# A change to a kernel

A Trainium2 kernel in raw Bass for eight cores. Each change is traced through the code before it is run; then its result is given, and at the end why.

## The inputs

From the reference program:

~~~python
kernel_name = 'mk_adaln_d1_jaxref_2048_6e315a'
~~~

The reference program's inputs, by name, type and shape, before any split over the cores:

~~~text
L0_attn_x: float32 [8, 2048, 2048]
L0_attn_Wq: float32 [2048, 2048]
L0_attn_Wk: float32 [2048, 2048]
L0_attn_Wv: float32 [2048, 2048]
L0_attn_Wo: float32 [2048, 2048]
L0_ffn_router_weight: float32 [8, 2048]
L0_ffn_gate_up_proj: float32 [8, 2816, 2048]
L0_ffn_down_proj: float32 [8, 2048, 1408]
L0_ffn_sh_gate_w: float32 [5632, 2048]
L0_ffn_sh_up_w: float32 [5632, 2048]
L0_ffn_sh_down_w: float32 [2048, 5632]
L0_ffn_shared_gate_w: float32 [1, 2048]
L0_c: float32 [8, 2048]
L0_wmod: float32 [2048, 12288]
~~~

## The kernel

This version passes the check below. Parts that the changes do not touch are left out, as marked.

~~~python
import contextlib
import numpy as np
import concourse.bass as bass
import concourse.mybir as mybir
from concourse.bass_utils import run_bass_kernel_spmd
F32 = mybir.dt.float32
F16 = mybir.dt.float16
I32 = mybir.dt.int32
I8 = mybir.dt.int8
AF = mybir.ActivationFunctionType
ALU = mybir.AluOpType
AX = mybir.AxisListType.X
KC = 16
S = 2048
D = 2048
EPS = 1e-5
DENOM = float(np.sqrt(np.float32(2048.0)) / np.float32(2048.0))
NE = 8
IM = 11
NQ = 4
NBANK = 8
RING_PANELS = ((3, 1), (3, 2))
RING_ATT = 5
RING_FFN = 7
NYST = 6
NPREV = 4
NFB = 14
NT = 16
SIZES = (4,) * 8 + (2,) * 4 + (1,) * 3
NSL = len(SIZES)
BASE = tuple(128 * sum(SIZES[:s]) for s in range(NSL))
ROWS = 128 * sum(SIZES)
NROWT = sum(SIZES)
MODC = {0: "sa", 1: "ca", 2: "ga", 3: "sb", 4: "cb", 5: "gb"}
MODF = (1, 2, 4, 5, 7, 8, 10, 11)
COLOF = {"sa": 0, "ca": 16, "sb": 32, "cb": 48}
SEMS = (
    "cons_in", "c_in", "cf_in", "smask_in", "rtsg_in", "siluc_ok", "silucb_ok",
    "group_done", "w_used", "mrow_ok", "modcol_ok", "gate_ok",
    "ln_stat", "ln_aggr", "rs_ok", "ln_rec", "xn_ok", "t1_ok", "hsc_ok",
    "k_ok", "kv_ok", "scan_ok", "vhat_ok", "wog_ok", "x1_ok", "t2_ok",
    "route", "sig_ok", "e2_ok", "gidx_ok",
    "sil_ok", "hid_ok", "ts_ok", "ssil_ok", "shid_ok", "y_ok", "yd_ok", "dw_in",
    "r_ok", "rsum_ok", "gated_ok", "base_ok", "ftmp_ok", "fin_ok", "eps_ok",
    "vv_ok", "mod_used",
)
def gate_or_up(q, n):
    return ("G", q, n // 2, "gu"[n % 2], (0, 1, 2, 3))
def program():
    p = []
    for q in range(8):
        p += [("LN", 2 * q), ("LN", 2 * q + 1), ("T1", q)]
        if q % 2 == 1:
            p += [("MOD", q // 2), ("COL", q // 2)]
    p += [("HSC",)]
    for f in range(16):
        for c in range(4):
            p += [("QKV", f, c)]
            if c == 0 and f - 1 in MODF and MODC[(4 + MODF.index(f - 1)) // 2] in COLOF:
                p += [("COL", 4 + MODF.index(f - 1))]
        if f in MODF:
            p += [("MOD", 4 + MODF.index(f))]
        if f >= 12:
            p += [("WOLD", 2 * (f - 12)), ("WOLD", 2 * (f - 12) + 1)]
    p += [("WOLD", n) for n in range(8, 16)]
    for t in range(4):
        p += [("WO", t, (0, 1))]
    for t in range(4):
        p += [("WO", t, (2, 3)), ("LN", 16 + t)]
    for t in range(4, 16):
        if t % 2 == 0:
            p += [("T2", t // 2 - 2)]
        p += [("WO", t, (0, 1, 2, 3)), ("LN", 16 + t)]
    p += [("T2", 6)]
    p += [("FFN",)]
# ... lines 76 to 90 left out
    for n, s in enumerate(order):
        nxt = order[n + 1] if n + 1 < NSL else None
        more = [("TS", nxt, t) for t in range(SIZES[nxt])] if nxt is not None else []
        for i in range(IM):
            slots += [("SG", s, i)]
            if i == 1 and nxt is not None:
                slots += [("GA", nxt, t) for t in range(min(2, SIZES[nxt]))]
        if nxt is not None:
            slots += more[:2]
        for pn in range(4):
            slots += [("SD", s, pn)]
            if pn == 0 and len(more) > 2:
                slots += [("GA", nxt, t) for t in range(2, len(more))]
            if pn == 2:
# ... lines 105 to 141 left out
def cover(steps):
    out = list(steps)
    for st in steps:
        if st[0] == "SG" and st[2] == 0:
            i = out.index(st)
            last = max((j for j in range(i) if out[j][0] == "TS" and out[j][1] == st[1]),
                       default=None)
            if last is not None and not any(x[0] in "GD" for x in out[last:i]):
                j = next((j for j in range(i, len(out)) if out[j][0] in "GD"), None)
                if j is not None:
                    out.insert(i, out.pop(j))
    return out
def spread(a, cost, b, time):
    suma, sumb = sum(map(cost, a)), sum(map(time, b))
    out, ia, done, at = [], 0, 0.0, 0.0
    for x in b:
        while ia < len(a) and done * sumb <= at * suma:
            done += cost(a[ia])
            out.append(a[ia])
            ia += 1
        out.append(x)
        at += time(x)
    return out + a[ia:]
def finals():
    return [(t, pn) for pn in range(4) for t in range(NT)]
# ... lines 167 to 169 left out
        self.place, self.turn, self.before = [], [], []
# ... lines 171 to 182 left out
                self.group(("mod", fs, 0), sem, by)
                self.group(("mod", fs, 1), sem, by)
# ... lines 185 to 252 left out
    def group(self, key, sem, by=1):
        self.count[sem] = self.count.get(sem, 0) + by
        self.g[key] = len(self.freed)
        self.freed.append((sem, self.count[sem]))
        self.last = len(self.freed)
    def use(self):
        self.wused += 1
        return "w_used", self.wused
    def weights(self, key, source, sem, value):
        n = self.load[key] = len(self.used)
        slot = self.next % self.ring
        self.next += 1
        self.place.append(slot)
        self.before.append(self.last_in.get(slot))
        self.turn.append(1 if self.before[n] is None else self.turn[self.before[n]] + 1)
        self.last_in[slot] = n
        self.used.append((sem, value))
        self.source.append(source)
R_COPY = 1
R_TOP = 17
R_RANK = R_TOP + 13
R_SLOT = 13
R_SLOTS = R_RANK + R_SLOT * NSL
R_TOK = R_SLOTS + 14
R_ALL = R_TOK + 4
def _build():
# ... lines 279 to 285 left out
    def dram(name, shape, dtype, kind="ExternalInput"):
        return nc.dram_tensor(name, shape, dtype, kind=kind).ap()
    X = dram("X", [S, D], F32)
    CC = dram("CC", [128, 16], F32)
    CONSTS = dram("CONSTS", [128, 384], F16)
    CF = dram("CF", [128, 42], F32)
    SMASK = dram("SMASK", [128, 128], F32)
    IOTA = dram("IOTA", [128, 144], F16)
    WQKV = dram("WQKV", [16, 3, 128, 2048], F32)
    WO = dram("WO", [16, 128, 2048], F32)
    WMOD = dram("WMOD", [12, 8, 128, 2048], F32)
    GUP = dram("GUP", [NE * 22 * 128, 2048], F32)
    DWA = dram("DWA", [NE * 8 * 128, 2048], F32)
    DWB = dram("DWB", [NE * 4 * 128, 1536], F32)
    SHGU = dram("SHGU", [88, 128, 2048], F32)
    SHD = dram("SHD", [4, 4, 128, 11, 512], F32)
    RTSG = dram("RTSG", [128, 144], F32)
    OUT = dram("OUT", [S, D], F32, "ExternalOutput")
    X1 = dram("X1", [S, D], F32, "Internal")
    H2N = dram("H2N", [S, D], F16, "Internal")
    Y = dram("Y", [ROWS, D], F16, "Internal")
    SH = dram("SH", [S, D], F16, "Internal")
    def sbuf(name, shape, dtype):
        return nc.alloc_sbuf_tensor(name, shape, dtype).ap()
    ra = sbuf("ra", [128, 104448], I8)
    rb = [sbuf("rb0", [128, 32768], I8), sbuf("rb1", [128, 32768], I8)]
    s1 = sbuf("s1", [128, 4096], I8)
    wring = sbuf("wring", [128, RING_FFN * 4096], I8)
    late = wring[:, RING_ATT * 4096:RING_FFN * 4096]
    gab = sbuf("gab", [128, 4096], I8)
    gb16 = sbuf("gb16", [128, 2048], F16)
    def carve(region, off, dtype, *shape):
        n = int(np.prod(shape)) * (2 if dtype == F16 else 4)
        ap = region[:, off:off + n].bitcast(dtype)
        if len(shape) == 2:
            ap = ap.rearrange("p (a b) -> p a b", b=shape[-1])
        if len(shape) == 3:
            ap = ap.rearrange("p (a b c) -> p a b c", b=shape[1], c=shape[2])
        return ap
    xt = [carve(rb[0], 8192 * i, F32, 2048) for i in range(4)]
    xn = [carve(late, 4096 * i, F16, 2048) for i in range(2)]
    silucb = carve(s1, 0, F16, KC, 128)
    mrow = carve(ra, 98304, F16, 1024)
    h1 = carve(ra, 0, F16, KC, 2048)
    kst = [carve(ra, 100352 + 1024 * i, F16, 512) for i in range(2)]
    kv = [carve(late, 2048 * i, F32, 512) for i in range(2)]
    kvt = [carve(late, 4096 + 2048 * i, F32, 512) for i in range(2)]
    mring = [carve(ra, 65536 + 4096 * i, F16, 2, 1024) for i in range(8)]
    vh = [carve(rb[i], 0, F16, KC, 1024) for i in range(2)]
    wo_t = [carve(ra, 65536, F16, KC, 512), carve(ra, 81920, F16, KC, 512),
            carve(ra, 0, F16, KC, 512), carve(ra, 16384, F16, KC, 512)]
    x1t = [carve(ra, 32768 + 8192 * i, F32, 2048) for i in range(4)]
    xn2 = [carve(late, 0, F16, 2048), carve(late, 4096, F16, 2048),
           carve(ra, 98304, F16, 2048), carve(s1, 0, F16, 2048)]
    ga16 = carve(gab, 0, F16, 2048)
    h2 = vh
    hid = carve(ra, 0, F16, IM, 2048)
    xg = carve(ra, 45056, F16, KC, 512)
    stag = [carve(ra, 61440 + 4096 * i, F16, 2048) for i in range(2)]
    hids = carve(ra, 69632, F16, IM, 512)
    yst = [carve(ra, 80896 + 1024 * i, F16, 512) for i in range(NYST)]
    sgt = [carve(ra, 87040 + 1024 * i, F16, 512) for i in range(4)]
    ssgt = [carve(ra, 91136 + 1024 * i, F16, 512) for i in range(2)]
    dw = carve(ra, 93184, F16, IM, 512)
    dr = [carve(wring, 12288 * i, F16, IM, 512) for i in range(2)]
    prev = [carve(s1, 1024 * i, F16, 512) for i in range(NPREV)]
    rt = ra[:, 69632:80896]
    lgt = carve(rt, 0, F32, NT, 9)
    rA = carve(rt, 1024, F32, NT, 8)
# ... lines 355 to 373 left out
    hif = carve(rt, 8576, F16, 2 * NT)
    ohl = carve(ra, 45056, F16, 2 * NT, 128)
    ohh = carve(ra, 53248, F16, 2 * NT, NROWT)
    idg = carve(gab, 0, I32, NSL, 22)
    ida = carve(gab, 1408, I32, NSL, 8)
# ... lines 379 to 384 left out
    rtsg = carve(gab, 2816, F16, 144)
    ya = [carve(ra, 45056 + 4096 * i, F16, 2048) for i in range(2)]
    yb = [carve(ra, 53248 + 4096 * i, F16, 2048) for i in range(2)]
    sht = [carve(ra, 61440 + 4096 * i, F16, 2048) for i in range(2)]
    x1h = [carve(ra, 69632 + 4096 * i, F32, 1024) for i in range(2)]
    gated = carve(s1, 0, F32, 1024)
    fbuf = [carve(ra, 45056 + 2048 * i, F32, 512) for i in range(NFB)]
    ftmp = [carve(ra, 45056 + 2048 * (NFB + i), F32, 512) for i in range(2)]
    cons = sbuf("cons", [128, 384], F16)
    ident, ones1, tri = cons[:, 0:128], cons[:, 128:256], cons[:, 256:384]
    cf = sbuf("cf", [128, 42], F32)
    idxw = cf[:, 0:8]
    bgu, bda, bdb = cf[:, 8:30], cf[:, 30:38], cf[:, 38:42]
    craw = sbuf("c_raw", [128, 16], F32)
    siluc = sbuf("silu_c", [128, 16], F16)
    modv = sbuf("modv", [128, 64], F32)
    stats = sbuf("stats", [128, 24], F32)
    mv = sbuf("mv", [128, 2], F32)
    rs = sbuf("rs", [128, 1], F32)
    rr = sbuf("rr", [128, 1], F32)
    eps = sbuf("eps", [128, 1], F32)
    ps = [stack.enter_context(nc.psum_tensor(f"ps{i}", [128, 512], F32)).ap()
          for i in range(NBANK)]
    sem = {n: stack.enter_context(nc.semaphore(n)) for n in SEMS}
    def sems(name, n):
        return [stack.enter_context(nc.semaphore(f"{name}{i}")) for i in range(n)]
    mod_in = sems("mod_in", 8)
    slot_in = sems("slot_in", RING_FFN)
    wo_in = sems("wo_in", 4)
    xt_in = sems("xt_in", 4)
    xr_in = sems("xr_in", 4)
    x1_sent = sems("x1_sent", 4)
    h2n_sent = sems("h2n_sent", 4)
    stag_in = sems("stag_in", 2)
    yst_sent = sems("yst_sent", NYST)
    dr_in = sems("dr_in", 2)
    prev_in = sems("prev_in", NPREV)
    yg_in = sems("yg_in", 2)
    sht_in = sems("sht_in", 2)
    x1h_in = sems("x1h_in", 2)
    base_sent = sems("base_sent", 2)
    fb_in = sems("fb_in", NFB)
    fb_sent = sems("fb_sent", NFB)
    def bank(key):
        return ps[pl.g[key] % NBANK]
    def bank16(key):
        return bank(key).bitcast(F16)
    def done(key):
        return pl.g[key] + 1
    def slot(n):
        s = pl.place[n]
        return wring[:, s * 4096:(s + 1) * 4096].bitcast(F16)
    def slot3(n, k, c):
        return slot(n)[:, 0:k * c].rearrange("p (k c) -> p k c", c=c)
    def vtile(t):
        return vh[t // 8], (t % 8) * 128
    LAST_QKV = done(("q", 15, 3))
    LAST_WO = done(("wo", 15, 3))
    LAST_SD = done(("sd", order[-1], 3, SIZES[order[-1]] - 1))
    LAST_TS = done(("ts", order[-1], SIZES[order[-1]] - 1, 1))
    N_Y = len(pl.y)
    def ysent(y):
        return yst_sent[y % NYST], 16 * (y // NYST + 1)
    def pe_program():
        pe = nc.tensor
        def wait_bank(key):
            g = pl.g[key]
            if g >= NBANK:
                name, value = pl.freed[g - NBANK]
                pe.wait_ge(sem[name], value)
        def wait_load(key):
            n = pl.load[key]
            pe.wait_ge(slot_in[pl.place[n]], 16 * pl.turn[n])
            return n
        def mod(fs):
            row = MODC[fs // 2] in COLOF
            a, b = bank(("mod", fs, 0)), bank(("mod", fs, 1))
            if row:
                a, b = a[0:1, :], b[0:1, :]
            else:
                pe.wait_ge(sem["silucb_ok"], 1)
            wait_bank(("mod", fs, 0))
            wait_bank(("mod", fs, 1))
            for kk in range(8):
                if fs < 4:
                    w = slot3(wait_load(("mod", fs, kk)), 2, 1024)
                else:
                    pe.wait_ge(mod_in[kk], 16 * (fs - 3))
                    w = mring[kk]
                for j in range(2):
                    k = 2 * kk + j
                    lhs = siluc[:, k:k + 1] if row else silucb[:, k, :]
                    ma = pe.matmul(a, lhs, w[:, j, 0:512], start=(k == 0), stop=(k == KC - 1))
                    mb = pe.matmul(b, lhs, w[:, j, 512:1024], start=(k == 0), stop=(k == KC - 1))
                if kk < 7:
                    mb.then_inc(sem["w_used" if fs < 4 else "mod_used"], 1)
            ma.then_inc(sem["group_done"], 1)
            mb.then_inc(sem["group_done"], 1)
        def col(fs):
            wait_bank(("col", fs))
            pe.wait_ge(sem["mrow_ok"], mrow_no[fs])
            for j in range(8):
                m = pe.matmul(bank(("col", fs))[:, j:j + 1], mrow[0:1, j * 128:(j + 1) * 128],
                              ones1[0:1, 0:1], start=True, stop=True)
            m.then_inc(sem["group_done"], 1)
        def t1(p):
            pe.wait_ge(sem["xn_ok"], 2 * p + 2)
            for b in range(4):
                wait_bank(("t1", p, b))
                for kk in range(4):
                    for j in range(2):
                        k = 4 * b + kk
                        m = pe.transpose(
                            bank16(("t1", p, b))[:, kk * 256 + j * 128:kk * 256 + (j + 1) * 128],
                            xn[j][:, k * 128:(k + 1) * 128], ident)
                m.then_inc(sem["group_done"], 1)
        def qkv(f, c):
            for w in "kvq":
                n = wait_load((w, f))
                wait_bank((w, f, c))
                for k in range(KC):
                    if f == 0 and c == 0 and w == "k":
                        pe.wait_ge(sem["hsc_ok"], k + 1)
                    m = pe.matmul(bank((w, f, c)), slot3(n, KC, 128)[:, k, :],
                                  h1[:, k, c * 512:(c + 1) * 512],
                                  start=(k == 0), stop=(k == KC - 1))
                m.then_inc(sem["group_done"], 1)
        def wo(t, pns):
            v, c0 = vtile(t)
            pe.wait_ge(sem["vhat_ok"], 64)
            for pn in pns:
                pe.wait_ge(wo_in[pn], 64)
                wait_bank(("wo", t, pn))
                for k in range(KC):
                    m = pe.matmul(bank(("wo", t, pn)), v[:, k, c0:c0 + 128], wo_t[pn][:, k, :],
                                  start=(k == 0), stop=(k == KC - 1))
                m.then_inc(sem["group_done"], 1)
        def t2(p):
            pe.wait_ge(sem["xn_ok"], 16 + 2 * p + 2)
            for b in range(4):
                wait_bank(("t2", p, b))
                for kk in range(4):
                    for j in range(2):
                        k = 4 * b + kk
                        m = pe.transpose(
                            bank16(("t2", p, b))[:, kk * 256 + j * 128:kk * 256 + (j + 1) * 128],
                            xn2[(2 * p + j) % 4][:, k * 128:(k + 1) * 128], ident)
                m.then_inc(sem["group_done"], 1)
        def router():
            pe.wait_ge(sem["t2_ok"], 128)
            pe.wait_ge(sem["rtsg_in"], 16)
            wait_bank("rt")
            for t in range(NT):
                v, c0 = vtile(t)
                for k in range(KC):
                    m = pe.matmul(bank("rt")[:, t * 16:t * 16 + 9], v[:, k, c0:c0 + 128],
                                  rtsg[:, k * 9:(k + 1) * 9], start=(k == 0),
                                  stop=(k == KC - 1))
            m.then_inc(sem["group_done"], 1)
        def prefix():
            wait_bank("pfx")
            pe.wait_ge(sem["route"], R_TOP)
            flat = rMh.rearrange("p a b -> p (a b)")
            pe.matmul(bank("pfx")[:, 0:128], tri, flat, start=True, stop=True)
            pe.matmul(bank("pfx")[:, 128:256], ones1, flat, start=True,
                      stop=True).then_inc(sem["group_done"], 1)
        def tokens():
            wait_bank("tk")
            pe.wait_ge(sem["route"], R_TOK)
            for j in range(2 * NT):
                m = pe.matmul(bank("tk")[:, 0:NROWT], ohl[:, j, :], ohh[:, j, :],
                              start=(j == 0), stop=(j == 2 * NT - 1))
            m.then_inc(sem["group_done"], 1)
        def gate_up(q, i, w, cs):
            n = wait_load((w, q, i))
            for c in cs:
                if q == 0 and i == 0:
                    pe.wait_ge(sem["t2_ok"], 32 * (c + 1))
                wait_bank((w, q, i, c))
                v = h2[c // 2]
                for k in range(KC):
                    m = pe.matmul(bank((w, q, i, c)), slot3(n, KC, 128)[:, k, :],
                                  v[:, k, (c % 2) * 512:(c % 2 + 1) * 512],
                                  start=(k == 0), stop=(k == KC - 1))
                m.then_inc(sem["group_done"], 1)
        def slot_tr(s, t):
            m = pl.tileno[s, t]
            pe.wait_ge(stag_in[m % 2], 16 * (m // 2 + 1))
            for b in range(2):
                wait_bank(("ts", s, t, b))
                for kk in range(8):
                    k = 8 * b + kk
                    x = pe.transpose(bank16(("ts", s, t, b))[:, kk * 128:(kk + 1) * 128],
                                     stag[m % 2][:, k * 128:(k + 1) * 128], ident)
                x.then_inc(sem["group_done"], 1)
        def slot_gate_up(s, i):
            wd = SIZES[s] * 128
            pe.wait_ge(sem["ts_ok"], KC * (pl.tileno[s, SIZES[s] - 1] + 1))
            for w in ("sg", "su"):
                n = wait_load((w, s, i))
                wait_bank((w, s, i))
                for k in range(KC):
                    m = pe.matmul(bank((w, s, i))[:, 0:wd], slot3(n, KC, 128)[:, k, :],
                                  xg[:, k, 0:wd], start=(k == 0), stop=(k == KC - 1))
                m.then_inc(sem["group_done"], 1)
        def slot_down(s, pn):
            pe.wait_ge(sem["shid_ok"], IM * (pl.slotno[s] + 1))
            n = [wait_load(("sd", s, pn, kg)) for kg in range(3)]
            for t in range(SIZES[s]):
                wait_bank(("sd", s, pn, t))
                for k in range(IM):
                    m = pe.matmul(bank(("sd", s, pn, t)), hids[:, k, t * 128:(t + 1) * 128],
                                  slot(n[k // 4])[:, (k % 4) * 512:(k % 4 + 1) * 512],
                                  start=(k == 0), stop=(k == IM - 1))
                m.then_inc(sem["group_done"], 1)
        def shared_down(q, pn):
# ... lines 601 to 604 left out
            else:
                w = dw
                pe.wait_ge(sem["dw_in"], 48 * (4 * q + pn + 1 - (2 if (q, pn) == (3, 3) else 0)))
            for t in range(NT):
                wait_bank(("d", q, pn, t))
# ... lines 610 to 612 left out
                m.then_inc(sem["group_done"], 1)
# ... lines 614 to 649 left out
    def act_program():
        act = nc.scalar
        nrow = [0]
        def ln(t):
            act.wait_ge(sem["ln_aggr"], t + 1)
            act.activation(rs, mv[:, 1:2], AF.Sqrt, bias=eps).then_inc(sem["rs_ok"], 1)
        def mod(fs):
            if MODC[fs // 2] not in COLOF:
                return
            if nrow[0]:
                act.wait_ge(sem["modcol_ok"], nrow[0])
            nrow[0] += 1
            for h in range(2):
                act.wait_ge(sem["group_done"], done(("mod", fs, h)))
                act.copy(mrow[0:1, h * 512:(h + 1) * 512],
                         bank(("mod", fs, h))[0:1, :]).then_inc(sem["mrow_ok"], 1)
        def t1(p):
            for b in range(4):
                act.wait_ge(sem["group_done"], done(("t1", p, b)))
                act.copy(h1[:, 4 * b:4 * b + 4, p * 256:(p + 1) * 256],
                         bank16(("t1", p, b)).rearrange("p (k c) -> p k c", c=256)).then_inc(
                             sem["t1_ok"], 1)
        def qkv(f, c):
            n = f * 4 + c
            act.wait_ge(sem["group_done"], done(("k", f, c)))
            if n >= 2:
                act.wait_ge(sem["kv_ok"], n - 1)
            act.copy(kst[n % 2], bank(("k", f, c))).then_inc(sem["k_ok"], 1)
        def t2(p):
            v, c0 = vh[p // 4], (p % 4) * 256
            act.wait_ge(sem["modcol_ok"], 8)
            for k in range(KC):
                b = k // 4
                if k % 4 == 0:
                    act.wait_ge(sem["group_done"], done(("t2", p, b)))
                act.activation(v[:, k, c0:c0 + 256],
                               bank16(("t2", p, b))[:, (k % 4) * 256:(k % 4 + 1) * 256],
                               AF.Identity,
                               bias=modv[:, COLOF["sb"] + k:COLOF["sb"] + k + 1],
                               scale=modv[:, COLOF["cb"] + k:COLOF["cb"] + k + 1]).then_inc(
                                   sem["t2_ok"], 1)
        def top():
            act.wait_ge(sem["route"], R_COPY)
            act.activation(sig, lgt[:, :, 8], AF.Sigmoid).then_inc(sem["sig_ok"], 1)
            act.wait_ge(sem["route"], 13)
            act.activation(v16[4], v16[3], AF.Exp).then_inc(sem["e2_ok"], 1)
        def gate(q, i, cs):
            for c in cs:
                n = (q * IM + i) * 4 + c
                act.wait_ge(sem["group_done"], done(("g", q, i, c)))
                if n >= 4:
                    act.wait_ge(sem["hid_ok"], n - 3)
                act.activation(sgt[c], bank(("g", q, i, c)), AF.Silu).then_inc(sem["sil_ok"], 1)
        def slot_gate_up(s, i):
            n = pl.slotno[s] * IM + i
            wd = SIZES[s] * 128
            act.wait_ge(sem["group_done"], done(("sg", s, i)))
            if n >= 2:
                act.wait_ge(sem["shid_ok"], n - 1)
            act.activation(ssgt[n % 2][:, 0:wd], bank(("sg", s, i))[:, 0:wd],
                           AF.Silu).then_inc(sem["ssil_ok"], 1)
        def wait_yst(y):
            if y >= NYST:
                act.wait_ge(*ysent(y - NYST))
        def slot_down(s, pn):
            for t in range(SIZES[s]):
                y = pl.y["sd", s, pn, t]
                act.wait_ge(sem["group_done"], done(("sd", s, pn, t)))
                wait_yst(y)
                act.copy(yst[y % NYST], bank(("sd", s, pn, t))).then_inc(sem["y_ok"], 1)
        def shared_down(pn):
            for t in range(NT):
                y = pl.y["d", 0, pn, t]
                act.wait_ge(sem["group_done"], done(("d", 0, pn, t)))
                wait_yst(y)
                act.activation(yst[y % NYST], bank(("d", 0, pn, t)), AF.Copy,
                               scale=sig[:, t:t + 1]).then_inc(sem["y_ok"], 1)
# ... lines 727 to 729 left out
        for st in prog:
            kind, a = st[0], st[1:]
            if kind == "LN":
                ln(*a)
            elif kind == "MOD":
                mod(*a)
            elif kind == "T1":
                t1(*a)
            elif kind == "QKV":
                qkv(*a)
            elif kind == "T2":
                t2(*a)
            elif kind == "R" and a[0] == "top":
                top()
            elif kind == "G" and a[2] == "g":
                gate(a[0], a[1], a[3])
            elif kind == "SG":
                slot_gate_up(*a)
            elif kind == "SD":
                slot_down(*a)
            elif kind == "D" and a[0] == 0:
                shared_down(a[1])
    def dve_program():
        dve = nc.vector
        rn = [0]
        gates = [0]
        nh = [0]
        def ln(t):
            src, n = (xt[t % 4], t) if t < 16 else (x1t[t % 4], t - 16)
            if t < 16:
                dve.wait_ge(xt_in[t % 4], 16 * (t // 4 + 1))
            else:
                dve.wait_ge(sem["x1_ok"], x1_no[n])
            if t:
                dve.wait_ge(sem["ln_aggr"], t)
            for j in range(4):
                m = dve.bn_stats(stats[:, 6 * j:6 * j + 6], src[:, 512 * j:512 * (j + 1)])
            m.then_inc(sem["ln_stat"], 1)
            dve.wait_ge(sem["ln_stat"], t + 1)
            if t:
                dve.wait_ge(sem["xn_ok"], t)
            dve.bn_aggr(mv, stats).then_inc(sem["ln_aggr"], 1)
            dve.wait_ge(sem["rs_ok"], t + 1)
            dve.reciprocal(rr, rs).then_inc(sem["ln_rec"], 1)
            dve.wait_ge(sem["ln_rec"], t + 1)
            if t < 16:
                dst = xn[t % 2]
                if t >= 2:
                    dve.wait_ge(sem["group_done"], done(("t1", t // 2 - 1, 3)))
            else:
                dst = xn2[n % 4]
                if n >= 4:
                    dve.wait_ge(sem["group_done"], done(("t2", n // 2 - 2, 3)))
                    dve.wait_ge(h2n_sent[n % 4], 16 * (n // 4))
            dve.tensor_scalar(dst, src, mv[:, 0:1], rr, op0=ALU.subtract,
                              op1=ALU.mult).then_inc(sem["xn_ok"], 1)
        def mod(fs):
            if MODC[fs // 2] in COLOF:
                return
            dst = ga16 if MODC[fs // 2] == "ga" else gb16
            for h in range(2):
                o = (fs % 2) * 1024 + h * 512
                g = dst[:, o:o + 512]
                b = bank(("mod", fs, h))
                dve.wait_ge(sem["group_done"], done(("mod", fs, h)))
                dve.tensor_scalar(g, b, 0.0, 2.0, op0=ALU.is_ge, op1=ALU.mult).then_inc(
                    sem["gate_ok"], 1)
                dve.wait_ge(sem["gate_ok"], gates[0] + 1)
                dve.scalar_tensor_tensor(b, g, -1.0, b, op0=ALU.add, op1=ALU.mult).then_inc(
                    sem["gate_ok"], 1)
                dve.wait_ge(sem["gate_ok"], gates[0] + 2)
                dve.tensor_single_scalar(b, b, 0.25, ALU.max).then_inc(sem["gate_ok"], 1)
                dve.wait_ge(sem["gate_ok"], gates[0] + 3)
                dve.scalar_tensor_tensor(g, g, -1.0, b, op0=ALU.add, op1=ALU.mult).then_inc(
                    sem["gate_ok"], 1)
                gates[0] += 4
        def col(fs):
            v = MODC[fs // 2]
            c0 = COLOF[v] + 8 * (fs % 2)
            dve.wait_ge(sem["group_done"], done(("col", fs)))
            dve.tensor_single_scalar(modv[:, c0:c0 + 8], bank(("col", fs))[:, 0:8],
                                     1.0 if v in ("ca", "cb") else 0.0, ALU.add).then_inc(
                                         sem["modcol_ok"], 1)
        def hscale():
            dve.wait_ge(sem["t1_ok"], 32)
            dve.wait_ge(sem["modcol_ok"], 4)
            for k in range(KC):
                dve.tensor_scalar(h1[:, k, :], h1[:, k, :],
                                  modv[:, COLOF["ca"] + k:COLOF["ca"] + k + 1],
                                  modv[:, COLOF["sa"] + k:COLOF["sa"] + k + 1],
                                  op0=ALU.mult, op1=ALU.add).then_inc(sem["hsc_ok"], 1)
        def qkv(f, c):
            n = f * 4 + c
            dve.wait_ge(sem["k_ok"], n + 1)
            dve.wait_ge(sem["group_done"], done(("v", f, c)))
            if n >= 2:
                dve.wait_ge(sem["scan_ok"], n - 1)
            dve.tensor_mul(kv[n % 2], kst[n % 2], bank(("v", f, c))).then_inc(sem["kv_ok"], 1)
            dve.wait_ge(sem["kv_ok"], n + 1)
            if n >= 2:
                dve.wait_ge(sem["vhat_ok"], n - 1)
            if n:
                dve.wait_ge(sem["scan_ok"], n)
            start = kvt[(n - 1) % 2][:, 511:512] if c else 0.0
            dve.tensor_tensor_scan(kvt[n % 2], kv[n % 2],
                                   ones1[:, 0:1].broadcast_to([128, 512]), start,
                                   op0=ALU.add, op1=ALU.mult).then_inc(sem["scan_ok"], 1)
            dve.wait_ge(sem["scan_ok"], n + 1)
            dve.wait_ge(sem["group_done"], done(("q", f, c)))
            dve.scalar_tensor_tensor(vh[c // 2][:, f, (c % 2) * 512:(c % 2 + 1) * 512],
                                     bank(("q", f, c)), DENOM, kvt[n % 2], op0=ALU.mult,
                                     op1=ALU.mult).then_inc(sem["vhat_ok"], 1)
        def wo(t, pns):
            for pn in pns:
# ... lines 844 to 846 left out
                dve.wait_ge(sem["group_done"], done(("wo", t, pn)))
# ... lines 848 to 850 left out
                dve.wait_ge(xr_in[t % 4], 16 * (t // 4 + 1))
                dve.tensor_tensor(x1t[t % 4][:, cols], b, x1t[t % 4][:, cols],
                                  op=ALU.add).then_inc(sem["x1_ok"], 1)
            x1_no[t] = nh[0]
        def seq(inst):
            inst.then_inc(sem["route"], 1)
            rn[0] += 1
            dve.wait_ge(sem["route"], rn[0])
        def wide(v):
            return v.unsqueeze(2).broadcast_to([128, NT, 8])
        def wide8(v):
            return v.unsqueeze(1).broadcast_to([128, NT, 8])
# ... lines 863 to 865 left out
            dve.wait_ge(sem["group_done"], done("rt"))
            dve.wait_ge(sem["group_done"], done(("t2", 7, 3)))
# ... lines 868 to 889 left out
            dve.wait_ge(sem["group_done"], done("pfx"))
# ... lines 891 to 932 left out
        def pos():
# ... lines 934 to 956 left out
            seq(dve.tensor_scalar(exs, exs, -1.0, 8.0, op0=ALU.mult, op1=ALU.add))
            def ids(dst, n, base):
                e = exs.unsqueeze(2).broadcast_to([128, NSL, n])
                b = base.unsqueeze(1).broadcast_to([128, NSL, n])
                seq(dve.scalar_tensor_tensor(dst, e, 128.0 * n, b, op0=ALU.mult, op1=ALU.add))
# ... lines 962 to 964 left out
        def slot_tokens():
            dve.wait_ge(sem["group_done"], done("tk"))
            dve.tensor_copy(gidx, bank("tk")[:, 0:NROWT]).then_inc(sem["gidx_ok"], 1)
        def gated_up(q, i, cs):
            if q == 0 and i == 8:
                for j in range(4):
                    dve.wait_ge(x1_sent[j], 64)
            for c in cs:
                n = (q * IM + i) * 4 + c
                dve.wait_ge(sem["sil_ok"], n + 1)
                dve.wait_ge(sem["group_done"], done(("u", q, i, c)))
                dve.tensor_mul(hid[:, i, c * 512:(c + 1) * 512], sgt[c],
                               bank(("u", q, i, c))).then_inc(sem["hid_ok"], 1)
        def slot_tr(s, t):
            for k in range(KC):
                if k % 8 == 0:
                    dve.wait_ge(sem["group_done"], done(("ts", s, t, k // 8)))
                dve.tensor_scalar(xg[:, k, t * 128:(t + 1) * 128],
                                  bank16(("ts", s, t, k // 8))[:, (k % 8) * 128:(k % 8 + 1) * 128],
                                  modv[:, COLOF["cb"] + k:COLOF["cb"] + k + 1],
                                  modv[:, COLOF["sb"] + k:COLOF["sb"] + k + 1],
                                  op0=ALU.mult, op1=ALU.add).then_inc(sem["ts_ok"], 1)
        def slot_gate_up(s, i):
            n = pl.slotno[s] * IM + i
            wd = SIZES[s] * 128
            dve.wait_ge(sem["ssil_ok"], n + 1)
            dve.wait_ge(sem["group_done"], done(("su", s, i)))
            dve.tensor_mul(hids[:, i, 0:wd], ssgt[n % 2][:, 0:wd],
                           bank(("su", s, i))[:, 0:wd]).then_inc(sem["shid_ok"], 1)
        def shared_more(q, pn):
            for t in range(NT):
                y = pl.y["d", q, pn, t]
                n = ((q - 1) * 4 + pn) * NT + t
                dve.wait_ge(sem["group_done"], done(("d", q, pn, t)))
                dve.wait_ge(prev_in[n % NPREV], 16 * (n // NPREV + 1))
                dve.wait_ge(*ysent(y - NYST))
                dve.scalar_tensor_tensor(yst[y % NYST], bank(("d", q, pn, t)), sig[:, t:t + 1],
                                         prev[n % NPREV], op0=ALU.mult, op1=ALU.add).then_inc(
                                             sem["yd_ok"], 1)
# ... lines 1004 to 1034 left out
                dve.wait_ge(sem["group_done"], done(("d", 3, pn, t)))
# ... lines 1036 to 1043 left out
        dve.memset(eps, EPS).then_inc(sem["eps_ok"], 1)
        dve.wait_ge(sem["siluc_ok"], 1)
        dve.tensor_copy(silucb, siluc.unsqueeze(2).broadcast_to([128, KC, 128])).then_inc(
            sem["silucb_ok"], 1)
        dve.wait_ge(sem["cons_in"], 16)
        dve.wait_ge(sem["cf_in"], 16)
        for st in prog:
            kind, a = st[0], st[1:]
            if kind == "LN":
                ln(*a)
            elif kind == "MOD":
                mod(*a)
            elif kind == "COL":
                col(*a)
            elif kind == "HSC":
                hscale()
            elif kind == "QKV":
                qkv(*a)
            elif kind == "WO":
                wo(*a)
            elif kind == "R":
                {"top": top, "rank": rank, "slot": greedy, "pos": pos}[a[0]](*a[1:])
            elif kind == "G" and a[2] == "u":
                gated_up(a[0], a[1], a[3])
            elif kind == "TK":
                slot_tokens()
            elif kind == "TS":
                slot_tr(*a)
            elif kind == "SG":
                slot_gate_up(*a)
            elif kind == "B":
                base(*a)
            elif kind == "D" and a[0] in (1, 2):
                shared_more(*a)
            elif kind == "D" and a[0] == 3:
                finish(a[1])
    def pool_program():
        gp = nc.gpsimd
        def column(ids):
            return bass.IndirectOffsetOnAxis(ap=ids, axis=0)
        def load(key):
# ... lines 1085 to 1088 left out
            elif pl.place[n] == RING_ATT:
                gp.wait_ge(sem["group_done"], done(("t2", 7, 3)))
                for i in range(4):
                    gp.wait_ge(h2n_sent[i], 64)
                gp.dma_start(rtsg, RTSG).then_inc(sem["rtsg_in"], 16)
            src = pl.source[n]
            what = src[0]
            dst = slot(n)
            into = slot_in[pl.place[n]]
            if what == "WMOD":
                gp.dma_start(dst, WMOD[src[1], src[2]]).then_inc(into, 16)
            elif what == "QKV":
                gp.dma_start(dst, WQKV[src[1], src[2]]).then_inc(into, 16)
            elif what == "SHGU":
                gp.dma_start(dst, SHGU[src[1]]).then_inc(into, 16)
            elif what == "GU":
                s, j = src[1:]
                gp.indirect_dma_start(dst, None, GUP, column(idg[:, s, j:j + 1]),
                                      bounds_check=gup_end,
                                      oob_is_err=False).then_inc(
                    into, 16)
            elif src[3] < 2:
                s, pn, kg = src[1:]
                gp.indirect_dma_start(dst, None, DWA,
                                      column(ida[:, s, 2 * pn + kg:2 * pn + kg + 1]),
                                      bounds_check=dwa_end, oob_is_err=False).then_inc(
# ... lines 1115 to 1121 left out
        def mod_load(fs, kk):
            if fs > 4 and kk < 7:
                gp.wait_ge(sem["mod_used"], 7 * (fs - 5) + kk + 1)
            elif fs > 4:
                gp.wait_ge(sem["group_done"], done(("mod", fs - 1, 1)))
            gp.dma_start(mring[kk], WMOD[fs, kk].rearrange(
                "p (j c) -> p j c", c=1024)).then_inc(mod_in[kk], 16)
        def wo_load(n):
            pn, kg = n // 4, n % 4
            if n == 0:
                gp.wait_ge(sem["group_done"], done(("mod", 11, 1)))
            if n == 8:
                gp.wait_ge(sem["group_done"], LAST_QKV)
            gp.dma_start(wo_t[pn][:, 4 * kg:4 * kg + 4, :],
                         WO[n].rearrange("p (k c) -> p k c", c=512)).then_inc(wo_in[pn], 16)
        def gather(s, t):
            m = pl.tileno[s, t]
            row = BASE[s] // 128 + t
            if m == 0:
                gp.wait_ge(sem["route"], R_ALL)
                gp.wait_ge(sem["gidx_ok"], 1)
                for j in range(4):
                    gp.wait_ge(x1_sent[j], 64)
            if m >= 2:
                gp.wait_ge(sem["group_done"], done(("ts", *tiles[m - 2], 1)))
            gp.indirect_dma_start(stag[m % 2], None, H2N, column(gidx[:, row:row + 1])).then_inc(
                stag_in[m % 2], 16)
        def down_load(q, pn):
            if (q, pn) in RING_PANELS:
                dst, into = dr[pn - 1], dr_in[pn - 1]
                gp.wait_ge(sem["group_done"], done(("u", 3, IM - 1, 3)))
            else:
                dst, into = dw, sem["dw_in"]
                if (q, pn) == (3, 3):
                    gp.wait_ge(sem["group_done"], done(("d", 3, 0, NT - 1)))
                elif q or pn:
                    gp.wait_ge(sem["group_done"], done(("d", q - (pn == 0), (pn - 1) % 4, NT - 1)))
            for k0, k1 in ((0, 4), (4, 8), (8, IM)):
                gp.dma_start(dst[:, k0:k1, :], SHD[q, pn][:, k0:k1, :]).then_inc(into, 16)
        def y_gather(t):
            if t == 0:
                gp.wait_ge(sem["group_done"], LAST_SD)
                for y in range(N_Y - NYST, N_Y):
                    gp.wait_ge(*ysent(y))
            if t >= 2:
                gp.wait_ge(sem["rsum_ok"], t - 1)
            gp.indirect_dma_start(ya[t % 2], None, Y, column(posi[:, 0, t:t + 1])).then_inc(
                yg_in[t % 2], 16)
            gp.indirect_dma_start(yb[t % 2], None, Y, column(posi[:, 1, t:t + 1])).then_inc(
                yg_in[t % 2], 16)
# ... lines 1172 to 1175 left out
        for st in prog:
            kind, a = st[0], st[1:]
            if kind == "MOD":
                for kk in range(8):
                    if a[0] < 4:
                        load(("mod", a[0], kk))
                    else:
                        mod_load(a[0], kk)
            elif kind == "QKV":
                if a[1] == 0:
                    for w in "kvq":
# ... lines 1187 to 1192 left out
            elif kind == "GA":
                gather(*a)
            elif kind == "SG":
                load(("sg", *a))
                load(("su", *a))
            elif kind == "SD":
                for kg in range(3):
                    load(("sd", *a, kg))
            elif kind == "DL":
                down_load(*a)
            elif kind == "B":
                y_gather(*a)
    def sp_program():
        sp = nc.sync
        def x_load(t):
            if t >= 4:
                sp.wait_ge(sem["xn_ok"], t - 3)
            sp.dma_start(xt[t % 4], X[t * 128:(t + 1) * 128, :]).then_inc(xt_in[t % 4], 16)
        def x_again(t):
            if t >= 4:
                sp.wait_ge(x1_sent[t % 4], 16 * (t // 4))
                sp.wait_ge(sem["xn_ok"], 16 + t - 3)
            sp.dma_start(x1t[t % 4], X[t * 128:(t + 1) * 128, :]).then_inc(xr_in[t % 4], 16)
        def ln2_out(t):
            sp.wait_ge(sem["x1_ok"], 8 + 2 * (t + 1) if t < 4 else 16 + 4 * (t - 3))
            sp.dma_start(X1[t * 128:(t + 1) * 128, :], x1t[t % 4]).then_inc(x1_sent[t % 4], 16)
            sp.wait_ge(sem["xn_ok"], 16 + t + 1)
            sp.dma_start(H2N[t * 128:(t + 1) * 128, :], xn2[t % 4]).then_inc(h2n_sent[t % 4], 16)
            if t + 4 < 16:
                x_again(t + 4)
        ny = {"y_ok": 0, "yd_ok": 0}
        def y_store(y, dst, name):
            ny[name] += 1
            sp.wait_ge(sem[name], ny[name])
            sp.dma_start(dst, yst[y % NYST]).then_inc(yst_sent[y % NYST], 16)
        def prev_load(q, pn, t):
            n = ((q - 1) * 4 + pn) * NT + t
            if n == 0:
                sp.wait_ge(sem["t2_ok"], 128)
                sp.wait_ge(h2n_sent[3], 64)
            if n >= NPREV:
                sp.wait_ge(sem["yd_ok"], n - NPREV + 1)
            sp.wait_ge(*ysent(pl.y["d", q - 1, pn, t]))
            sp.dma_start(prev[n % NPREV],
                         SH[t * 128:(t + 1) * 128, pn * 512:(pn + 1) * 512]).then_inc(
                             prev_in[n % NPREV], 16)
        def x1_half(n):
            t, h = n // 2, n % 2
            if n >= 2:
                sp.wait_ge(base_sent[n % 2], 16 * (n // 2))
            sp.dma_start(x1h[n % 2], X1[t * 128:(t + 1) * 128,
                                        h * 1024:(h + 1) * 1024]).then_inc(x1h_in[n % 2], 16)
        def sh_load(t):
            if t >= 2:
                sp.wait_ge(sem["gated_ok"], 2 * t - 2)
            sp.dma_start(sht[t % 2], SH[t * 128:(t + 1) * 128, :]).then_inc(sht_in[t % 2], 16)
        def base(t):
            if t == 0:
                sp.wait_ge(sem["group_done"], LAST_SD)
# ... lines 1252 to 1266 left out
        def f_load(e):
            t, pn = fin[e]
            if e == 0:
                for i in range(2):
                    sp.wait_ge(base_sent[i], 16 * NT)
            if e >= NFB:
                sp.wait_ge(fb_sent[e % NFB], 16 * (e // NFB))
            sp.dma_start(fbuf[e % NFB],
                         X1[t * 128:(t + 1) * 128, pn * 512:(pn + 1) * 512]).then_inc(
                             fb_in[e % NFB], 16)
        def f_store(e):
            t, pn = fin[e]
            sp.wait_ge(sem["fin_ok"], e + 1)
            sp.dma_start(OUT[t * 128:(t + 1) * 128, pn * 512:(pn + 1) * 512],
                         fbuf[e % NFB]).then_inc(fb_sent[e % NFB], 16)
# ... lines 1282 to 1286 left out
        sp.wait_ge(sem["group_done"], LAST_QKV)
# ... lines 1288 to 1294 left out
                sp.wait_ge(sem["group_done"], done(("t2", 7, 3)))
# ... lines 1296 to 1332 left out
_NC_CACHE = []
def _get_nc():
    if not _NC_CACHE:
        _NC_CACHE.append(_build())
    return _NC_CACHE[0]
def _prep_inputs(ins):
# ... lines 1339 to 1343 left out
    def panels(w):
        n = w.shape[0] // 128
        return w.T.reshape(16, 128, n, 128).transpose(2, 1, 0, 3).reshape(n, 128, 2048)
    p = np.arange(128, dtype=np.float32)[:, None]
    cf = np.concatenate([
        np.tile(8.0 - np.arange(8, dtype=np.float32), (128, 1)),
# ... lines 1350 to 1360 left out
    shared = {
# ... lines 1362 to 1365 left out
        "SMASK": np.tile((np.arange(128) % 16 != 0).astype(np.float32), (128, 1)),
        "IOTA": np.concatenate(
            [np.tile(np.arange(128), (128, 1)),
# ... lines 1369 to 1390 left out
def kernel(**ins):
    in_maps = _prep_inputs(ins)
    nc = _get_nc()
    res = run_bass_kernel_spmd(nc, in_maps, core_ids=list(range(8)))
    outs = [np.asarray(res.results[b]["OUT"]) for b in range(8)]
    return np.ascontiguousarray(np.stack(outs)).astype(np.float32)
~~~

## The check

Each version is built for the chip and then run in the instruction-level simulator with its race detector on. The run must end, and the outputs must be finite and agree with the reference within bounds. A version can fail by a data race, a semaphore race, a deadlock, NaN or inf, wrong values, a read of memory that it has not written, or a refusal by the build. The simulator fills memory that was never written with NaN and refuses most reads of bytes that still belong to an earlier tile.

## Change 1, to the kernel above

~~~diff
--- before.py
+++ after.py
@@ -48,12 +48,17 @@
     return ("G", q, n // 2, "gu"[n % 2], (0, 1, 2, 3))
 def program():
     p = []
-    for q in range(8):
-        p += [("LN", 2 * q), ("LN", 2 * q + 1), ("T1", q)]
-        if q % 2 == 1:
-            p += [("MOD", q // 2), ("COL", q // 2)]
-    p += [("HSC",)]
-    for f in range(16):
+    for q in range(2):
+        for t in (4 * q, 4 * q + 2):
+            p += [("LN", t), ("LN", t + 1), ("T1", t // 2)]
+        p += [("MOD", q), ("COL", q)]
+    for fs in (2, 3):
+        p += [("MOD", fs), ("COL", fs)]
+    p += [("HSC", 0), ("HSC", 1)] + [("LN", t) for t in range(8, 12)]
+    p += [("QKV", 0, 0), ("QKV", 0, 1), ("T1", 4), ("T1", 5), ("HSC", 2)]
+    p += [("LN", t) for t in range(12, 16)]
+    p += [("QKV", 0, 2), ("T1", 6), ("T1", 7), ("HSC", 3), ("QKV", 0, 3)]
+    for f in range(1, 16):
         for c in range(4):
             p += [("QKV", f, c)]
             if c == 0 and f - 1 in MODF and MODC[(4 + MODF.index(f - 1)) // 2] in COLOF:
@@ -322,8 +327,10 @@
         if len(shape) == 3:
             ap = ap.rearrange("p (a b c) -> p a b c", b=shape[1], c=shape[2])
         return ap
-    xt = [carve(rb[0], 8192 * i, F32, 2048) for i in range(4)]
-    xn = [carve(late, 4096 * i, F16, 2048) for i in range(2)]
+    xt = ([carve(rb[0], 8192 * i, F32, 2048) for i in range(1, 4)]
+          + [carve(rb[1], 8192 * i, F32, 2048) for i in range(1, 3)])
+    xn = ([carve(late, 4096 * i, F16, 2048) for i in range(2)]
+          + [carve(rb[1], 24576 + 4096 * i, F16, 2048) for i in range(2)])
     silucb = carve(s1, 0, F16, KC, 128)
     mrow = carve(ra, 98304, F16, 1024)
     h1 = carve(ra, 0, F16, KC, 2048)
@@ -411,7 +418,7 @@
     mod_in = sems("mod_in", 8)
     slot_in = sems("slot_in", RING_FFN)
     wo_in = sems("wo_in", 4)
-    xt_in = sems("xt_in", 4)
+    xt_in = sems("xt_in", 5)
     xr_in = sems("xr_in", 4)
     x1_sent = sems("x1_sent", 4)
     h2n_sent = sems("h2n_sent", 4)
@@ -496,15 +503,15 @@
                         k = 4 * b + kk
                         m = pe.transpose(
                             bank16(("t1", p, b))[:, kk * 256 + j * 128:kk * 256 + (j + 1) * 128],
-                            xn[j][:, k * 128:(k + 1) * 128], ident)
+                            xn[(2 * p + j) % 4][:, k * 128:(k + 1) * 128], ident)
                 m.then_inc(sem["group_done"], 1)
         def qkv(f, c):
             for w in "kvq":
                 n = wait_load((w, f))
                 wait_bank((w, f, c))
                 for k in range(KC):
-                    if f == 0 and c == 0 and w == "k":
-                        pe.wait_ge(sem["hsc_ok"], k + 1)
+                    if f == 0 and w == "k":
+                        pe.wait_ge(sem["hsc_ok"], KC * c + k + 1)
                     m = pe.matmul(bank((w, f, c)), slot3(n, KC, 128)[:, k, :],
                                   h1[:, k, c * 512:(c + 1) * 512],
                                   start=(k == 0), stop=(k == KC - 1))
@@ -755,9 +762,9 @@
         gates = [0]
         nh = [0]
         def ln(t):
-            src, n = (xt[t % 4], t) if t < 16 else (x1t[t % 4], t - 16)
+            src, n = (xt[t % 5], t) if t < 16 else (x1t[t % 4], t - 16)
             if t < 16:
-                dve.wait_ge(xt_in[t % 4], 16 * (t // 4 + 1))
+                dve.wait_ge(xt_in[t % 5], 16 * (t // 5 + 1))
             else:
                 dve.wait_ge(sem["x1_ok"], x1_no[n])
             if t:
@@ -773,9 +780,9 @@
             dve.reciprocal(rr, rs).then_inc(sem["ln_rec"], 1)
             dve.wait_ge(sem["ln_rec"], t + 1)
             if t < 16:
-                dst = xn[t % 2]
-                if t >= 2:
-                    dve.wait_ge(sem["group_done"], done(("t1", t // 2 - 1, 3)))
+                dst = xn[t % 4]
+                if t >= 4:
+                    dve.wait_ge(sem["group_done"], done(("t1", t // 2 - 2, 3)))
             else:
                 dst = xn2[n % 4]
                 if n >= 4:
@@ -810,12 +817,12 @@
             dve.tensor_single_scalar(modv[:, c0:c0 + 8], bank(("col", fs))[:, 0:8],
                                      1.0 if v in ("ca", "cb") else 0.0, ALU.add).then_inc(
                                          sem["modcol_ok"], 1)
-        def hscale():
-            dve.wait_ge(sem["t1_ok"], 32)
+        def hscale(c):
+            dve.wait_ge(sem["t1_ok"], 8 * (c + 1))
             dve.wait_ge(sem["modcol_ok"], 4)
             for k in range(KC):
-                dve.tensor_scalar(h1[:, k, :], h1[:, k, :],
-                                  modv[:, COLOF["ca"] + k:COLOF["ca"] + k + 1],
+                part = h1[:, k, c * 512:(c + 1) * 512]
+                dve.tensor_scalar(part, part, modv[:, COLOF["ca"] + k:COLOF["ca"] + k + 1],
                                   modv[:, COLOF["sa"] + k:COLOF["sa"] + k + 1],
                                   op0=ALU.mult, op1=ALU.add).then_inc(sem["hsc_ok"], 1)
         def qkv(f, c):
@@ -1056,7 +1063,7 @@
             elif kind == "COL":
                 col(*a)
             elif kind == "HSC":
-                hscale()
+                hscale(*a)
             elif kind == "QKV":
                 qkv(*a)
             elif kind == "WO":
@@ -1205,9 +1212,11 @@
     def sp_program():
         sp = nc.sync
         def x_load(t):
-            if t >= 4:
-                sp.wait_ge(sem["xn_ok"], t - 3)
-            sp.dma_start(xt[t % 4], X[t * 128:(t + 1) * 128, :]).then_inc(xt_in[t % 4], 16)
+            if t >= 5:
+                sp.wait_ge(sem["xn_ok"], t - 4)
+            if t == 8:
+                sp.wait_ge(sem["group_done"], done(("mod", 2, 1)))
+            sp.dma_start(xt[t % 5], X[t * 128:(t + 1) * 128, :]).then_inc(xt_in[t % 5], 16)
         def x_again(t):
             if t >= 4:
                 sp.wait_ge(x1_sent[t % 4], 16 * (t // 4))
~~~

### Trace

1. The diff, hunk by hunk.
- `program()`: LN/T1 0 to 7 first, MOD/COL 0 to 3, `("HSC", 0)`, `("HSC", 1)`, LN 8 to 11, QKV (0,0) and (0,1), T1 4 and 5, HSC 2, LN 12 to 15, QKV (0,2), T1 6 and 7, HSC 3, QKV (0,3). The `f` loop starts at 1.
- `xt`: five tiles, `rb[0]` bytes 8192 to 32768 and `rb[1]` bytes 8192 to 24576. `xn`: four tiles, `late` 0 and 4096, `rb[1]` 24576 and 28672.
- `xt_in`: five semaphores.
- PE `t1`: reads `xn[(2 * p + j) % 4]`. PE `qkv`: waits `hsc_ok` at `KC * c + k + 1` for `f == 0`.
- DVE `ln`: `xt[t % 5]`, `xn[t % 4]`, and for t >= 4 a wait on T1 number t//2-2.
- `hscale(c)`: 512 columns per call, `t1_ok` at 8(c+1). The dispatch passes the argument.
- SP `x_load`: ring of five, and an added wait at t = 8 on `("mod", 2, 1)`.

2. Does the `xt` ring of five count correctly? Tile 0 uses xt[0], `xt_in[0]` at 16. Tile 5 waits `xn_ok` >= 1 in SP, so LN 0 has read xt[0], and LN 5 waits `xt_in[0]` >= 32. Tile 15 waits `xn_ok` >= 11, so LN 10 has finished, and LN 15 waits `xt_in[0]` >= 64, the fourth load. There is one in-flight DMA per semaphore. These counts close.

3. Can the new waits block each other? LN 4 waits T1 0, LN 8 waits T1 2, LN 10 waits T1 3, LN 12 waits T1 4 and LN 14 waits T1 5. Each of these T1 steps precedes the LN in `program()`. The load of tile 8 waits for MOD 2, which needs no LN past 7. No cycle appears among the printed lines. Parts of `sp_program`, `load` and the planning class are left out, so their order is not settled here.

4. Does `hscale` see finished columns and does PE see scaled ones? HSC 0 waits `t1_ok` >= 8, that is T1 0 and 1, which write columns 0 to 511. HSC 3 waits 32, T1 6 and 7. Each call increments `hsc_ok` 16 times; QKV (0,2) waits 33 to 48 and QKV (0,3) 49 to 64. `modcol_ok` >= 4 comes from COL 0 to 3, all earlier in DVE order. The operands are SBUF slices on VectorE with [128,1] scalars. This closes.

5. Do early `vh` writes meet live `xt` or high `xn`? `vh[i]` takes 2048 bytes per f, so QKV with f = 0 writes bytes 0 to 2047 of `rb[0]` and `rb[1]`. The new `xt` tiles start at 8192, f = 4, and the high `xn` tiles start at 24576, f = 12. LN 0 to 15 and all T1 steps precede f = 1 in DVE and PE order, and the f = 4 write waits `group_done` for its own q group, later than T1 7 on PE. That explains the moved offsets, and it closes.

6. What else shares `late`? Unchanged lines: `kv = [carve(late, 2048 * i, F32, 512) for i in range(2)]` and `kvt = [carve(late, 4096 + 2048 * i, F32, 512) for i in range(2)]`. Each is 2048 bytes. So kv[0] is `late` 0 to 2047, kv[1] 2048 to 4095, kvt[0] 4096 to 6143, kvt[1] 6144 to 8191. xn[0] is `late` 0 to 4095 and xn[1] is 4096 to 8191. Formerly every T1 preceded every QKV. Now QKV (0,0) and (0,1) sit between LN 8 to 11 and T1 4.

7. Which rows sit in xn[0] and xn[1] at that moment? LN 8 writes `xn[8 % 4]` = xn[0], and LN 9 writes xn[1]. T1 4 reads `xn[(2 * 4 + j) % 4]`, so exactly xn[0] and xn[1]. DVE order is LN 8 to 11, then `qkv(0, 0)` and `qkv(0, 1)`. Hence `dve.tensor_mul(kv[n % 2], ...)` with n = 0 overwrites the first half of xn[0], and n = 1 the second half. The scans overwrite xn[1]. PE's T1 4 follows both QKV steps in its own queue.

8. Could some wait put T1 4 ahead of those writes? DVE `qkv(0, 0)` waits `k_ok` >= 1 and `group_done` for v(0,0); n = 0 adds no other wait before kv[0]. Both are met before PE reaches T1 4. For n = 1 the wait is v(0,1), also earlier than T1 4. Nothing holds DVE for T1 4.

9. Could some wait put T1 4 after those writes? PE waits `xn_ok` >= 10, given by LN 9 before `qkv(0, 0)` in DVE order, so it says nothing of kv. Number k(0,0) as G. QKV (0,0) takes G to G+2, (0,1) takes G+3 to G+5, and T1 4 takes G+6 to G+9. `wait_bank` looks eight groups back: T1 (4,0) needs G-2 and (4,1) needs G-1, groups from before QKV. T1 (4,2) needs only G, the k bank, which ScalarE's copy drains. QKV (0,1) itself waits `hsc_ok` up to 32, given before LN 8. So no edge runs from the kv[0] product to the first transposes.

10. Do bytes coincide? T1 (4,0) reads k = 0 to 3, columns 0 to 511 of xn[0], bytes 0 to 1023 of `late`. The kv[0] write covers bytes 0 to 2047. PE and DVE touch the same SBUF bytes, one writing, in neither order. The Trainium skill's architecture page says engines are independent and run in parallel, ordered only by semaphores, and calls unsynchronised concurrent access to the same memory a real hazard. This is a data race whatever the timing. xn[1] bytes 0 to 1023 meet kvt[0] the same way.

11. Is the later half the same? T1 6 reads `xn[(12 + j) % 4]`, xn[0] and xn[1] again, written by LN 12 and 13 before `("QKV", 0, 2)`. `qkv(0, 2)` has n = 2 and writes kv[0] and kvt[0], so T1 6 meets the same overlap. In addition, LN 12 and 13 overwrite `late` while kvt[1], bytes 6144 to 8191, still holds the carry that `qkv(0, 2)` reads through `kvt[(n - 1) % 2][:, 511:512]`. Its last column is bytes 8188 to 8191, inside xn[1]. That one is ordered on DVE and simply destroys the carry.

12. Weighing. The carry loss in step 11 is certain and would give wrong or non-finite values at the end of a run. The unordered PE read against the DVE kv[0] write of steps 9 and 10 exists on every schedule and is met earlier, at T1 4, with the race detector on. No printed wait produces a deadlock before that. The forecast is a data race between T1 4's transposes and the `kv`/`kvt` writes in `late`, with wrong values as the fallback.

Verdict before the run: it fails with a data race (chance of passing: 3 in 100).

### Result

The version failed with a data race.

~~~text
RaceCondition: Single-core race (core 0)
WRITE(wring) without proper synchronization with prior op READ(wring) which is PE instruction #385, but this WRITE is only synchronized with PE instructions through #320.
Prior Instruction I-535 :  PE Matmult out=[dt.float16@ps2_set:[[1024, 128], [1, 128]]] in=[dt.float16@cons_set:[[384, 128], [1, 128]], dt.float16@wring_set+10240:[[14336, 128], [1, 128]]] start_tensor_calc=True stop_tensor_calc=True is_transpose=True tile_size=(128, 128) tile_position=(0, 0) 
Current Instruction I-27082 : DVE TensorTensor out=[dt.float32@wring_set+5120:[[7168, 128], [1, 512]]] in=[dt.float16@ra_set+50176:[[52224, 128], [1, 512]], dt.float32@ps5_set:[[512, 128], [1, 512]]] op=AluOpType.mult  update:S[kv_ok]++1
~~~

## Trying a fix

Step 10 found it: `ps2` is group 34, T1 (4,0), reading `wring` byte 20480 as PE #385; the product from `ps5`, v(0,0), writes `kv[0]` there, ordered only through #320. Steps 10 and 11 cover `kvt`. The two low `xn` tiles need bytes outside `late`, idle until f = 2.

~~~diff
--- before.py
+++ after.py
@@ -330,5 +330,5 @@
     xt = ([carve(rb[0], 8192 * i, F32, 2048) for i in range(1, 4)]
           + [carve(rb[1], 8192 * i, F32, 2048) for i in range(1, 3)])
-    xn = ([carve(late, 4096 * i, F16, 2048) for i in range(2)]
+    xn = ([carve(rb[i], 4096, F16, 2048) for i in range(2)]
           + [carve(rb[1], 24576 + 4096 * i, F16, 2048) for i in range(2)])
     silucb = carve(s1, 0, F16, KC, 128)
~~~

The low `xn` tiles take bytes 4096 to 8191 of `rb[0]` and `rb[1]`, below every `xt` tile and above the f = 0 rows of `vh`. The f = 2 writes wait for q groups behind T1 7, so reuse is ordered. `late` then holds only `kv` and `kvt`, and the scan's carry survives. No space is added. The remaining risk is the left-out planning code, which may assume that the QKV steps of one f stand together. Chance of passing: 88 in 100.

The patched version passed the check.

The run confirms that, with `xn[0]` and `xn[1]` at bytes 4096 to 8191 of `rb[0]` and `rb[1]`, the version passes; the risk that the forecast saw in the left-out planning code did not show. It was not run on a chip. The patch cures the fault, adds no wait and gives up none of the interleaving. "need bytes outside `late`" is too strong: moving `kv` and `kvt` to free bytes would part them as well. "`late` then holds only `kv` and `kvt`" is true only of the phase up to the last QKV: `xn2[0]`, `xn2[1]` and the last two slots of `wring` use those bytes later.

## Why change 1 failed

Where two engines access the same bytes and at least one of them writes, the accesses need an order through semaphores; otherwise the data need separate bytes. The rule comes from the message and the Trainium skill's architecture page. In the passing kernel every T1 preceded QKV on PE, so the product's wait for v(0,0) covered all of them. A chip could be harmed by this race (not run): in the simulator the reported read came before the product, but nothing holds that order, and an early product corrupts T1 4's input.

The trace in hindsight. The forecast was right, by the right cause. Step 9 decided it: T1 (4,0) needs only group 26 freed, T1 (4,1) group 27, and both `xn_ok` 10, none of which follows the kv[0] write. Step 8's conclusion, that nothing holds DVE for T1 4, is the other side, and the message bears it out.

Step 8 is false in "Both are met before PE reaches T1 4": `k_ok` comes from ScalarE's copy, which PE first needs at T1 (4,2), group 36. For n = 1 it also omits `k_ok` >= 2. The conclusion stands, since no order is needed either way. Step 1 is loose in "LN/T1 0 to 7 first": these are LN 0 to 7 with T1 0 to 3, and MOD and COL 0 come between T1 1 and LN 4.

The message names neither step 11's carry loss nor T1 6. By the code, LN 13 would overwrite `kvt[1]`; the patched version has neither overlap. Steps 3 and 9 lean on bookkeeping partly left out; the bank and PE instruction numbers in the message agree with step 9's group order, and the patched version ran to its end, so no deadlock lay behind the race.

To carry over. When transposes are interleaved with work that formerly followed all of them, list every buffer carved from the same bytes as their inputs, and check that each write comes after every read of the value that it overwrites, or give the buffers separate bytes.
